# A change to a kernel

A Trainium2 kernel in raw Bass. Each change is traced through the code before it is run; then its result is given, and at the end why.

## The inputs

From the reference program:

~~~python
kernel_name = 'mk_adj_preln_d2_adj_128_7fbbe4'
~~~

The reference program's inputs, by name, type and shape:

~~~text
x: float32 [16, 1024, 128]
adj: float32 [16, 1024, 1024]
nodemask: int32 [16, 1024]
L0_gnn_W0: float32 [128, 128]
L0_gnn_b0: float32 [128]
L0_gnn_W1: float32 [128, 128]
L0_gnn_b1: float32 [128]
L0_gnn_W2: float32 [128, 128]
L0_gnn_b2: float32 [128]
L1_gnn_Wr1: float32 [128, 128]
L1_gnn_Wx1: float32 [128, 128]
L1_gnn_b1: float32 [128]
L1_gnn_g1: float32 [128]
L1_gnn_be1: float32 [128]
L1_gnn_Wr2: float32 [128, 128]
L1_gnn_Wx2: float32 [128, 128]
L1_gnn_b2: float32 [128]
L1_gnn_g2: float32 [128]
L1_gnn_be2: float32 [128]
L1_gnn_Wr3: float32 [128, 128]
L1_gnn_Wx3: float32 [128, 128]
L1_gnn_b3: float32 [128]
L1_gnn_g3: float32 [128]
L1_gnn_be3: float32 [128]
L1_gnn_Wl: float32 [384, 128]
L1_gnn_bl: float32 [128]
~~~

## The kernel

This version passes the check below. Parts that the changes do not touch are left out, as marked.

~~~python
from contextlib import ExitStack
import numpy as np
import concourse.bass as bass
from concourse import mybir
F32 = mybir.dt.float32
F32R = mybir.dt.float32r
F16 = mybir.dt.float16
BF16 = mybir.dt.bfloat16
FP8 = mybir.dt.float8e4
U8 = mybir.dt.uint8
I32 = mybir.dt.int32
ALU = mybir.AluOpType
# ... lines 13 to 15 left out
N = 1024
D = 128
NK = 8
# ... lines 19 to 22 left out
Q = 4
# ... lines 24 to 28 left out
def bc(ap, n):
    return ap.unsqueeze(2).to_broadcast([ap.shape[0], ap.shape[1], n])
def blk(k):
    return slice(k * 128, k * 128 + 128)
# ... lines 33 to 36 left out
def over_rows(row):
    return row.unsqueeze(1).to_broadcast([128, NK, 128])
class Scope:
    def __init__(self, nc, ctx, name, bank=None):
        self.nc, self.ctx, self.name, self.bank, self.taken = nc, ctx, name, bank, 0
    def sb(self, name, shape, dt=F32):
        return self.ctx.enter_context(self.nc.sbuf_tensor(f"{self.name}_{name}", shape, dt))
    def ps(self, name, shape, dt=F32):
        return self.ctx.enter_context(self.nc.psum_tensor(f"{self.name}_{name}", shape, dt))
    def sems(self, names):
        names = names.split()
        if self.bank is None:
            return {n: self.ctx.enter_context(self.nc.semaphore(f"{self.name}_{n}")) for n in names}
        first, self.taken = self.taken, self.taken + len(names)
        assert self.taken <= len(self.bank)
        return dict(zip(names, self.bank[first:]))
# ... lines 53 to 56 left out
        if act:
            block.scalar(act)
        if dve:
            block.vector(dve)
        if pool:
            block.gpsimd(pool)
        if sp:
            block.sync(sp)
def clear(e, bank):
    nums = [s.num for s in bank]
    e.sem_clear(range(nums[0], nums[-1] + 1))
def build(nc, A):
    with ExitStack() as top:
        def sb(name, shape, dt=F32):
            return top.enter_context(nc.sbuf_tensor(name, shape, dt))
        C = {}
        C["ident"] = sb("ident", [128, 128])
        C["ident8"] = sb("ident8", [128, 128], FP8)
# ... lines 75 to 82 stand in the diff
        C["flags"] = sb("flags", [128, 128])
        C["flag"] = sb("flag", [128, 1], I32)
        S = {}
        for n in ("x1", "z1", "z2", "ag1", "ag2"):
            S[n] = nc.dram_tensor(f"scr_{n}", [G, 128, N], F32, kind="Internal").ap()
        S["keep"] = nc.dram_tensor("scr_keep", [G, NK, 128, N], U8, kind="Internal").ap()
        C["bank"] = [[top.enter_context(nc.semaphore(f"bank{b}_{i}")) for i in range(BANK)] for b in range(2)]
        C["adj"] = [sb(f"adj{i}", [128, NK, N]) for i in range(2)]
        setup(nc, A, C)
        layer0(nc, A, C, S)
        unsettled = changed(nc, C)
        with nc.If(unsettled > 0):
            dilate_all(nc, A, C, S)
        C["adj"].append(sb("adj2", [128, NK, N]))
        C["onesf"] = sb("onesf", [128, 128])
        C["W"] = sb("W", [128, 12, 128])
        C["rows"] = sb("rows", [128, 10, 128])
        C["cols"] = sb("cols", [128, 6])
# ... lines 101 to 112 left out
def setup(nc, A, C):
    with ExitStack() as ctx:
        P = Scope(nc, ctx, "s", C["bank"][1])
        S = P.sems("mask ident low upper mine fills")
        mi = P.sb("mi", [128, 128], I32)
        t = P.sb("t", [128, 2, 128])
        def sp(e):
            e.dma_start(mi[:], A["mask"]).then_inc(S["mask"], 16)
            e.wait_ge(S["mask"], 16)
        def pool(e):
            e.memset(C["ident"][:], 0.0).then_inc(S["fills"], 1)
            e.memset(t[:, 0, :], 0.0).then_inc(S["fills"], 1)
            e.wait_ge(S["fills"], 1)
            e.affine_select(out=C["ident"][:], in_=C["ident"][:], compare_op=ALU.not_equal, fill=1.0, base=0,
                            pattern=[[-1, 128]], channel_multiplier=1).then_inc(S["ident"], 1)
            e.wait_ge(S["fills"], 2)
            e.affine_select(out=t[:, 0, :], in_=t[:, 0, :], compare_op=ALU.is_ge, fill=1.0, base=0,
                            pattern=[[-1, 128]], channel_multiplier=1).then_inc(S["low"], 1)
            e.wait_ge(S["ident"], 1)
            e.wait_ge(S["low"], 1)
            e.tensor_tensor(t[:, 1, :], t[:, 0, :], C["ident"][:], ALU.add).then_inc(S["upper"], 1)
# ... lines 134 to 149 stand in the diff
            e.tensor_copy(C["tri"][:], t[:, 0, :], saturate=False)
            e.wait_ge(S["upper"], 1)
            e.tensor_scalar(C["U2"][:, 0:128], t[:, 1, :], 2.0, None, ALU.mult)
            e.tensor_scalar(C["UL"][:, 0:128], t[:, 1, :], 2.0, None, ALU.mult)
        run(nc, dve=dve, pool=pool, sp=sp)
def weights(nc, A, C):
    with ExitStack() as ctx:
        P = Scope(nc, ctx, "w")
        S = P.sems("loads")
        def sp(e):
            e.dma_start(C["W"][:], A["W"]).then_inc(S["loads"], 16)
            e.dma_start(C["rows"][:], A["rows"].partition_broadcast(128)).then_inc(S["loads"], 16)
            e.dma_start(C["cols"][:], A["cols"]).then_inc(S["loads"], 16)
            e.wait_ge(S["loads"], 48)
        def dve(e):
            e.memset(C["onesf"][:], 1.0)
            e.tensor_tensor(C["mf2"][:], C["mf"][:], C["mf"][:], ALU.mult)
        run(nc, dve=dve, sp=sp)
def col8(t, g):
    return t[:, g * NK:g * NK + NK]
class DilationPlan:
# ... lines 171 to 200 left out
    def rowload(self):
        self.out.append(("row", self.rows))
        self.signs.append(("sign", self.rows))
# ... lines 204 to 207 left out
    def stage(self, load, odd, step):
        kind, *a = step
        if self.fills and odd:
# ... lines 211 to 238 left out
def layer0_plan():
# ... lines 240 to 248 left out
    lead, total, done, late = 12, 6 * G * NK, 0, []
    at, width = 0.0, sum(s[0] for s in dil.stages)
    agenda = {}
    def put(halves, steps):
        for h, s in zip(halves, steps):
# ... lines 254 to 258 left out
    for idx in range(2 * NK * 3 * G):
# ... lines 260 to 285 left out
        while done < len(dil.stages) and at * (total - lead) < (idx + 1 - lead) * width:
            flush()
            w, *stage = dil.stages[done]
            late += dil.stage(*stage)
            at += w
            done += 1
    flush()
    out += [("posta", 3 * G - 1), ("postb", 3 * G - 1)]
    for w, *stage in dil.stages[done:]:
        out.extend(dil.stage(*stage))
    return out
def round_of(n, r):
    return PER_QUAD * (n // NK) + sum(ROUNDS[:n % NK]) + r
def lows(n, i):
    return (Q * (NK - 1)) * (n // NK) + Q * (n % NK - 1) + i + 1
def ticks(n, r):
    return 9 * round_of(n, r) + n + (1 if r else 0)
def layer0(nc, A, C, S):
    with ExitStack() as ctx:
# ... lines 305 to 311 stand in the diff
        hT = [P.sb(f"hT{i}", [128, N]) for i in range(2)]
        Hr = [P.sb(f"Hr{i}", [128, NK, 128]) for i in range(2)]
        nh = [P.sb(f"nh{i}", [128, N], F32R) for i in range(2)]
        nl = [P.sb(f"nl{i}", [128, N], F32R) for i in range(2)]
        tmp = P.sb("tmp", [128, NK, 128])
        ew = [P.sb(f"ew{i}", [128, 512]) for i in range(3)]
        acc = [P.ps(f"acc{i}", [128, 512]) for i in range(2)]
        cos = [P.ps(f"cos{i}", [128, 512]) for i in range(2)]
        pp = P.ps("pp", [128, NK, 128])
        lnst, lnmv = P.sb("lnst", [128, NK, 6]), P.sb("lnmv", [128, NK, 2])
        lnsd, lnrs = P.sb("lnsd", [128, NK]), P.sb("lnrs", [128, NK])
        ss, s2, s3, rn = (P.sb(n, [128, NK]) for n in ("rnss", "rns2", "rns3", "rnrn"))
        AT = [P.sb(f"AT{i}", [128, NK, N], FP8) for i in range(Q)]
        R = [P.sb(f"R{i}", [128, NK, N], FP8) for i in range(Q)]
        ats = [P.sb(f"ats{i}", [128, 4, 128]) for i in range(2)]
        af = [P.sb(f"af{i}", [128, 512]) for i in range(3)]
        Ab = [P.sb(f"Ab{i}", [128, N], FP8) for i in range(2 * Q)]
        Au = P.sb("Au", [128, 128], FP8)
# ... lines 330 to 338 stand in the diff
        sm = {n: P.sb(f"sm_{n}", [128, Q]) for n in ("t", "sf", "sc", "va", "h", "b", "c", "b2")}
        Dp = P.ps("D", [128, 2, 512])
        mv4 = C["mv"][:].rearrange("p (g k) -> p g k", k=NK)
        plan = layer0_plan()
        def rank(i):
            return Dp[:, i // 2, (i % 2) * 144:(i % 2) * 144 + 144]
        def fill_of(f):
            quad, r = divmod(f, 2 * Q * NK)
            k, r = divmod(r, 2 * Q)
            return quad, k, r // 2, r % 2
        def row_of(r):
            n, c = divmod(r, 2 * Q)
            return n, c // 2, c % 2
        def sp(e):
            clear(e, C["bank"][1])
            e.dma_start(W[:], A["W"][:, 0:3, :]).then_inc(E["w"], 16)
            e.dma_start(rows[:], A["rows"][0:3, :].partition_broadcast(128)).then_inc(E["w"], 16)
            for kind, *a in plan:
                if kind == "adjload":
# ... lines 358 to 360 left out
                    e.dma_start(adj[g % 2][:, k, :], A["adjT"][g, blk(k), :]).then_inc(E[f"adj{g % 2}{k}"], 16)
# ... lines 362 to 379 left out
                elif kind == "fill":
                    f, = a
                    quad, k, i, h = fill_of(f)
                    if f > 1:
                        e.wait_ge(T["at"], f - 1)
                    e.dma_start(ats[h][:], A["adjT"][quad * Q + i][half(h), blk(k)].rearrange(
                        "(q p) n -> p q n", p=128)).then_inc(T[f"ats{h}"], 16)
                elif kind == "row":
                    r, = a
                    n, i, j = row_of(r)
                    if r > 2:
                        e.wait_ge(T["sign"], r - 2)
                    e.dma_start(af[r % 3][:], A["adj"][n // NK * Q + i, blk(n % NK), half(j)]).then_inc(
                        T[f"af{r % 3}"], 16)
                elif kind == "mask":
                    m, = a
                    e.wait_ge(T["kp"], 2 * m + 2)
                    e.dma_start(S["keep"][m // NK, m % NK], kp[m % 2][:].bitcast(U8)).then_inc(T[f"kps{m % 2}"], 16)
            e.wait_ge(E["xs"], 16 * G)
            e.wait_ge(T["kps0"], 16 * G * NK // 2)
            e.wait_ge(T["kps1"], 16 * G * NK // 2)
        def pool(e):
            for kind, *a in plan:
                if kind == "fill":
                    f, = a
                    quad, k, i, h = fill_of(f)
                    e.wait_ge(T[f"ats{h}"], 16 * (f // 2 + 1))
                    if quad:
                        e.wait_ge(T["wd"], 8 * (8 * (quad - 1) + k) + 2 * i + 2)
                    e.tensor_scalar(AT[i][:, 4 * h:4 * h + 4, blk(k)].bitcast(U8), ats[h][:], 0.0, ONE8,
                                    ALU.is_gt, ALU.mult).then_inc(T["at"], 1)
        def pe(e):
            def transposes(src, done):
                for k in range(NK):
                    t = e.transpose(pp[:, k, :], src(k), C["ident"][:])
                t.then_inc(done, 1)
            def count(i, src):
                e.matmul(rank(i)[:, 0:129], src, C["U2"][:, 0:129], start=True, stop=True).then_inc(T["ct"], 1)
            for kind, *a in plan:
# ... lines 419 to 426 left out
                elif kind == "ha":
# ... lines 428 to 436 left out
                    for k in range(NK):
                        t = e.matmul(pp[:, k, :], hT[g % 2][:, blk(k)], W[:, i, :], start=True, stop=True)
# ... lines 439 to 443 left out
                elif kind == "posta":
# ... lines 445 to 447 left out
                    transposes(lambda k: hT[UNITS[u][0] % 2][:, blk(k)], E["tpost"])
                elif kind == "cos":
# ... lines 450 to 456 left out
                    e.matmul(cos[j][:], n[:, blk(k)], n[:, half(j)], start=True, stop=False)
                    e.matmul(cos[j][:], n[:, blk(k)], m[:, half(j)], start=False, stop=False)
                    e.matmul(cos[j][:], m[:, blk(k)], n[:, half(j)], start=False, stop=True).then_inc(E["cos"], 1)
                elif kind == "agg":
                    idx, = a
                    u, k, j = idx // 16, idx % 16 // 2, idx % 2
                    e.wait_ge(E["ew"], idx + 1)
                    if k == 0 and u:
                        e.wait_ge(E["ev"], 2 * (u - 1) + j + 1)
                    e.matmul(acc[j][:], Hr[u % 2][:, k, :], ew[idx % 3][:], start=(k == 0),
                             stop=(k == NK - 1)).then_inc(E["agg"], 1)
                elif kind == "first":
                    n, i = a
                    quad, k = divmod(n, NK)
                    if k:
                        e.wait_ge(T["low"], lows(n, i))
                    else:
                        e.wait_ge(T["at"], 64 * quad + 8 * k + 2 * i + 2)
                        if quad and i == 0:
# ... lines 476 to 482 stand in the diff
                    n, r = a
                    rr = round_of(n, r)
                    for i in range(Q):
                        if i % 2 == 0:
                            e.wait_ge(T["vr"], Q * rr + i + 2)
                        e.wait_ge(T["sd"], Q * rr + i + 1)
                        count(i, Sd[i][(r + 1) % 2][:])
                elif kind == "wide":
                    n, i, j = a
                    k, K = n % NK, ROUNDS[n % NK]
# ... lines 493 to 508 stand in the diff
                    m, = a
                    quad, i, q = m // 32, m % 32 // NK, m % NK
# ... lines 511 to 517 stand in the diff
                            t = e.matmul(Dp[:, j, blk(b)], R[i][:, 4 * j + b, blk(q)], C["ident8"][:],
                                         start=True, stop=True)
                        t.then_inc(T["tr"], 1)
        def act(e):
            for kind, *a in plan:
                if kind == "lna":
                    g, = a
                    e.wait_ge(E["bag"], NK * (g + 1))
                    e.activation(lnsd[:], lnmv[:, :, 1], ACT.Sqrt, bias=C["eps"][:, 0:1]).then_inc(E["lnsd"], 1)
                elif kind == "lnc":
                    g, = a
                    e.wait_ge(E["tln"], g + 1)
                    if g > 1:
                        e.wait_ge(E["tpost"], g - 1)
                    e.activation(hT[g % 2][:], flat2(pp), ACT.Relu).then_inc(E["relu"], 1)
                elif kind == "hb":
                    u, = a
                    H = Hr[u % 2]
                    e.wait_ge(E["hr"], u + 1)
# ... lines 537 to 553 left out
                                 ACT.Relu if UNITS[u][1] < 2 else ACT.Copy).then_inc(E["ev"], 1)
                elif kind == "sign":
                    r, = a
                    n, i, j = row_of(r)
                    e.wait_ge(T[f"af{r % 3}"], 16 * (r // 3 + 1))
                    if n > 1:
                        e.wait_ge(T["rw"], 8 * (n - 2) + 2 * i + 2)
                    e.activation(Ab[Q * (n % 2) + i][:, half(j)], af[r % 3][:], ACT.Sign,
                                 saturate=False).then_inc(T["sign"], 1)
                elif kind == "rule":
                    n, r = a
                    e.wait_ge(T["ru"], ticks(n, r) + (10 if r == 0 else 9))
                    for i in range(Q):
                        e.activation(vr[:, i, :], rank(i)[:, 0:128], ACT.Abs, bias=sm["b2"][:, i:i + 1],
                                     scale=sm["sc"][:, i:i + 1]).then_inc(T["vr"], 1)
                elif kind == "wide":
                    n, i, j = a
                    c = 8 * n + 2 * i + j
# ... lines 572 to 587 stand in the diff
            base0 = base[:].rearrange("p b i c -> p (b i) c")[:, :, 0]
            for kind, *a in plan:
                if kind == "lna":
                    g, = a
                    x = xt if g == 1 else tmp
                    if g == 1:
                        e.wait_ge(E["xld"], 16)
                    else:
                        e.wait_ge(E["xl"], 16 * max(g, 1))
                    for k in range(NK):
                        e.bn_stats(lnst[:, k, :], x[:, k, :]).then_inc(E["bst"], 1)
                    for k in range(NK):
                        e.wait_ge(E["bst"], NK * g + k + 1)
                        e.bn_aggr(lnmv[:, k, :], lnst[:, k, :]).then_inc(E["bag"], 1)
                elif kind == "lnb":
                    g, = a
                    x = xt if g == 1 else tmp
                    e.wait_ge(E["lnsd"], g + 1)
# ... lines 606 to 609 left out
                    for k in range(NK):
                        t = e.tensor_scalar(tmp[:, k, :], x[:, k, :], lnmv[:, k, 0:1], lnrs[:, k:k + 1],
                                            ALU.subtract, ALU.mult)
# ... lines 613 to 625 left out
                elif kind == "hd":
# ... lines 627 to 630 left out
                    e.tensor_tensor(tmp[:], Hr[u % 2][:], bc(rn[:], 128), ALU.mult).then_inc(E["vn"], 1)
                elif kind == "ho":
                    u, = a
                    e.wait_ge(E["nh"], u + 1)
                    e.tensor_tensor(nl[u % 2][:], flat2(pp), nh[u % 2][:].bitcast(F32), ALU.subtract).then_inc(E["nl"], 1)
# ... lines 636 to 648 left out
                elif kind == "start":
                    n, i = a
                    quad, k = divmod(n, NK)
                    ab = Ab[Q * (n % 2) + i]
                    e.wait_ge(T["at"], 64 * quad + 8 * k + 2 * i + 2)
                    if n and i == 0:
                        e.wait_ge(T["rw"], 8 * n)
                    if k:
                        e.tensor_tensor(AT[i][:, 0:k, blk(k)], AT[i][:, 0:k, blk(k)], R[i][:, 0:k, blk(k)],
                                        ALU.is_gt, saturate=False).then_inc(T["low"], 1)
                    e.wait_ge(T["sign"], 8 * n + 2 * i + 2)
                    if i:
                        e.wait_ge(T["x"], Q * n + i)
                    e.scalar_tensor_tensor(Au[:], ab[:, blk(k)], 0.0, C["tri"][:], ALU.max, ALU.mult,
                                           saturate=False).then_inc(T["au"], 1)
                    e.wait_ge(T["au"], Q * n + i + 1)
                    e.scalar_tensor_tensor(X[i][:], AT[i][:, k, blk(k)], 2.0, Au[:], ALU.mult, ALU.subtract,
                                           saturate=False).then_inc(T["x"], 1)
                elif kind == "rule":
                    n, r = a
                    t0, g0, k = ticks(n, r), n // NK * Q, n % NK
                    mv = mv4[:, g0:g0 + Q, k]
                    e.wait_ge(T["ct"], Q * (round_of(n, r) + 1))
# ... lines 672 to 678 stand in the diff
                    e.wait_ge(T["ru"], t0 + 1)
                    e.tensor_scalar(sm["t"][:], flat4, 0.5, 0.5, ALU.add, ALU.mult).then_inc(T["ru"], 1)
                    e.scalar_tensor_tensor(sm["sc"][:], flat4, 10.5, mv, ALU.is_gt, ALU.mult).then_inc(T["ru"], 1)
                    e.scalar_tensor_tensor(sm["va"][:], flat4, 1.5, mv, ALU.is_gt, ALU.mult).then_inc(T["ru"], 1)
                    e.wait_ge(T["ru"], t0 + 2)
                    e.tensor_scalar(sm["sf"][:], sm["t"][:], MAGIC, MAGIC, ALU.add, ALU.subtract).then_inc(T["ru"], 1)
                    e.wait_ge(T["ru"], t0 + 3)
                    e.tensor_tensor(sm["c"][:], sm["sc"][:], base0, ALU.mult).then_inc(T["ru"], 1)
                    e.wait_ge(T["ru"], t0 + 4)
                    e.scalar_tensor_tensor(sm["h"][:], sm["sc"][:], -4.0, sm["va"][:], ALU.mult, ALU.add).then_inc(T["ru"], 1)
                    e.wait_ge(T["ru"], t0 + 7)
                    e.tensor_tensor(sm["b"][:], sm["sf"][:], sm["h"][:], ALU.mult).then_inc(T["ru"], 1)
                    e.wait_ge(T["ru"], t0 + 8)
                    e.tensor_tensor(sm["b2"][:], sm["b"][:], sm["c"][:], ALU.add).then_inc(T["ru"], 1)
                elif kind == "drop":
                    n, r = a
                    rr = round_of(n, r)
                    if r == 0:
                        e.wait_ge(T["x"], Q * n + Q)
                        if n:
                            e.wait_ge(T["v8"], Q * n)
                    for i in range(Q):
                        e.wait_ge(T["vr"], Q * rr + i + 1)
                        e.scalar_tensor_tensor(Sd[i][(r + 1) % 2][:], vr[:, i, :], sm["sf"][:, i:i + 1], X[i][:],
                                               ALU.is_equal, ALU.is_lt, saturate=False).then_inc(T["sd"], 1)
                elif kind == "check":
                    n, = a
                    rr = round_of(n, ROUNDS[n % NK] - 1)
                    for i in range(Q):
                        c = (n // NK * Q + i) * NK + n % NK
                        if i == 0:
                            e.wait_ge(T["sd"], Q * rr + Q)
                        else:
# ... lines 712 to 717 stand in the diff
                    e.wait_ge(T["av"], c + 1)
                    if quad and k == 0:
                        e.wait_ge(T["kp"], 64 * quad)
                    e.scalar_tensor_tensor(R[i][:, k, half(j)], v[c % 3][:], sm["sf"][:, i:i + 1],
                                           Ab[Q * (n % 2) + i][:, half(j)], ALU.not_equal, ALU.is_lt,
                                           saturate=False).then_inc(T["rw"], 1)
                elif kind == "mask":
                    m, = a
                    quad, i, q = m // 32, m % 32 // NK, m % NK
                    if m > 1:
                        e.wait_ge(T[f"kps{m % 2}"], 16 * (m // 2))
                    for j in range(2):
                        e.wait_ge(T["tr"], 2 * m + j + 1)
                        e.scalar_tensor_tensor(kp[m % 2][:, half(j)], Dp[:, j, :], 0.5, R[i][:, q, half(j)],
                                               ALU.is_lt, ALU.is_gt, saturate=False).then_inc(T["kp"], 1)
        run(nc, pe, act, dve, pool, sp)
def changed(nc, C):
    with ExitStack() as ctx:
        P = Scope(nc, ctx, "n")
        S = P.sems("sums total")
# ... lines 738 to 748 left out
def dilate_all(nc, A, C, S):
    with ExitStack() as ctx:
        P = Scope(nc, ctx, "g", C["bank"][1])
        E = P.sems("load at sign low x rank rule vr sd wd av b1 row tr kp")
        mi, mf, mv = P.sb("mi", [128, NK], I32), P.sb("mf", [128, NK]), P.sb("mv", [128, NK])
        AT, R = P.sb("AT", [128, NK, N], FP8), P.sb("R", [128, NK, N], FP8)
        ats, af = P.sb("ats", [128, NK, 128]), P.sb("af", [128, N])
        Ab, Au, X = P.sb("Ab", [128, N], FP8), P.sb("Au", [128, 128], FP8), P.sb("X", [128, 128], FP8)
        Sd, kp = P.sb("Sd", [128, 128], FP8), P.sb("kp", [128, N], FP8)
        base, cnt, b1 = P.sb("base", [128, 2]), P.sb("cnt", [128, 1]), P.sb("b1", [128, 1])
        vr, v = P.sb("vr", [128, 128], F16), P.sb("v", [128, N], F16)
        sm = {n: P.sb(f"sm_{n}", [128, 1]) for n in ("t", "sf", "sc", "va", "h", "b", "c", "b2")}
        Dp = P.ps("D", [128, 2, 512])
# ... lines 762 to 766 left out
        def rule(e, k, t0):
            m = mv[:, k:k + 1]
            e.tensor_tensor(cnt[:], Dp[:, 0, 128:129], base[:, 1:2], ALU.add).then_inc(E["rule"], 1)
            e.wait_ge(E["rule"], t0 + 1)
            e.tensor_scalar(sm["t"][:], cnt[:], 0.5, 0.5, ALU.add, ALU.mult).then_inc(E["rule"], 1)
            e.scalar_tensor_tensor(sm["sc"][:], cnt[:], 10.5, m, ALU.is_gt, ALU.mult).then_inc(E["rule"], 1)
            e.scalar_tensor_tensor(sm["va"][:], cnt[:], 1.5, m, ALU.is_gt, ALU.mult).then_inc(E["rule"], 1)
            e.wait_ge(E["rule"], t0 + 4)
            e.tensor_scalar(sm["sf"][:], sm["t"][:], MAGIC, MAGIC, ALU.add, ALU.subtract).then_inc(E["rule"], 1)
            e.tensor_tensor(sm["c"][:], sm["sc"][:], base[:, 0:1], ALU.mult).then_inc(E["rule"], 1)
            e.scalar_tensor_tensor(sm["h"][:], sm["sc"][:], -4.0, sm["va"][:], ALU.mult, ALU.add).then_inc(E["rule"], 1)
            e.wait_ge(E["rule"], t0 + 7)
            e.tensor_tensor(sm["b"][:], sm["sf"][:], sm["h"][:], ALU.mult).then_inc(E["rule"], 1)
            e.wait_ge(E["rule"], t0 + 8)
            e.tensor_tensor(sm["b2"][:], sm["b"][:], sm["c"][:], ALU.add).then_inc(E["rule"], 1)
        def removed(e):
            e.wait_ge(E["vr"], 1)
            e.scalar_tensor_tensor(Sd[:], vr[:], sm["sf"][:, 0:1], X[:], ALU.is_equal, ALU.is_lt,
                                   saturate=False).then_inc(E["sd"], 1)
        def ranks(e):
            e.activation(vr[:], Dp[:, 0, 0:128], ACT.Abs, bias=sm["b2"][:, 0:1],
                         scale=sm["sc"][:, 0:1]).then_inc(E["vr"], 1)
        def recount(e):
            e.wait_ge(E["sd"], 1)
            e.matmul(Dp[:, 0, 0:129], Sd[:], C["U2"][:, 0:129], start=True, stop=True).then_inc(E["rank"], 1)
        with nc.Fori(0, G) as g:
            def graph(t):
                return t[bass.ds(g, 1)]
            def prepare(k):
                def sp(e):
                    if k == 0:
                        e.dma_start(mi[:], A["mask"][:, bass.ds(g * NK, NK)]).then_inc(E["load"], 16)
                    e.dma_start(ats[:], graph(A["adjT"]).rearrange("o n m -> (o n) m")[:, blk(k)].rearrange(
                        "(q p) n -> p q n", p=128)).then_inc(E["load"], 16)
                    e.dma_start(af[:], graph(A["adj"]).rearrange("o n m -> (o n) m")[blk(k), :]).then_inc(E["load"], 16)
                    e.wait_ge(E["load"], 48 if k == 0 else 32)
                def pool(e):
                    e.wait_ge(E["load"], 48 if k == 0 else 32)
                    e.tensor_scalar(AT[:, :, blk(k)].bitcast(U8), ats[:], 0.0, ONE8, ALU.is_gt,
                                    ALU.mult).then_inc(E["at"], 1)
                def act(e):
                    e.wait_ge(E["load"], 48 if k == 0 else 32)
                    e.activation(Ab[:], af[:], ACT.Sign, saturate=False).then_inc(E["sign"], 1)
                def dve(e):
                    if k == 0:
                        e.wait_ge(E["load"], 48)
                        e.tensor_copy(mf[:], mi[:]).then_inc(E["low"], 1)
                        e.wait_ge(E["low"], 1)
                        e.tensor_scalar(mv[:], mf[:], 0.0, None, ALU.not_equal)
                stage(act=act, dve=dve, pool=pool, sp=sp)
            def start(k):
                others = [q for q in range(NK) if q != k]
# ... lines 819 to 825 stand in the diff
                    recount(e)
                def act(e):
                    e.wait_ge(E["rule"], 10)
                    ranks(e)
                def dve(e):
                    if k:
                        e.tensor_tensor(AT[:, 0:k, blk(k)], AT[:, 0:k, blk(k)], R[:, 0:k, blk(k)], ALU.is_gt,
                                        saturate=False)
                    e.scalar_tensor_tensor(Au[:], Ab[:, blk(k)], 0.0, C["tri"][:], ALU.max, ALU.mult,
                                           saturate=False).then_inc(E["low"], 1)
                    e.wait_ge(E["low"], 1)
                    e.scalar_tensor_tensor(X[:], AT[:, k, blk(k)], 2.0, Au[:], ALU.mult, ALU.subtract,
                                           saturate=False).then_inc(E["x"], 1)
                    e.wait_ge(E["rank"], 1)
                    e.tensor_copy(base[:], Dp[:, 0, 132:134]).then_inc(E["rule"], 1)
                    e.wait_ge(E["x"], 1)
                    e.wait_ge(E["rule"], 1)
                    rule(e, k, 1)
# ... lines 844 to 855 left out
            def wide(k):
                def pe(e):
                    for j in range(2):
                        for q in range(4 * j, 4 * j + 4):
                            t = e.matmul(Dp[:, j, q * 128 - j * 512:512], Sd[:] if q == k else AT[:, q, blk(k)],
                                         C["UL"][:, 0:512 - (q * 128 - j * 512)], start=(q == 4 * j),
                                         stop=(q == 4 * j + 3), skip_group_check=True)
                        t.then_inc(E["wd"], 1)
                def act(e):
                    e.wait_ge(E["wd"], 1)
                    e.activation(b1[:], Dp[:, 0, 511:512], ACT.Identity, bias=sm["b"][:, 0:1],
                                 scale=sm["sc"][:, 0:1]).then_inc(E["b1"], 1)
                    e.activation(v[:, half(0)], Dp[:, 0, :], ACT.Abs, bias=sm["b"][:, 0:1],
                                 scale=sm["sc"][:, 0:1]).then_inc(E["av"], 1)
                    e.wait_ge(E["wd"], 2)
                    e.wait_ge(E["b1"], 1)
                    e.activation(v[:, half(1)], Dp[:, 1, :], ACT.Abs, bias=b1[:, 0:1],
                                 scale=sm["sc"][:, 0:1]).then_inc(E["av"], 1)
                def dve(e):
                    for j in range(2):
                        e.wait_ge(E["av"], j + 1)
                        e.scalar_tensor_tensor(R[:, k, half(j)], v[:, half(j)], sm["sf"][:, 0:1], Ab[:, half(j)],
                                               ALU.not_equal, ALU.is_lt, saturate=False).then_inc(E["row"], 1)
                stage(pe=pe, act=act, dve=dve)
            def mask(q):
                def pe(e):
                    for j in range(2):
                        for b in range(4):
                            t = e.matmul(Dp[:, j, blk(b)], R[:, 4 * j + b, blk(q)], C["ident8"][:], start=True, stop=True)
                        t.then_inc(E["tr"], 1)
                def dve(e):
                    for j in range(2):
                        e.wait_ge(E["tr"], j + 1)
                        e.scalar_tensor_tensor(kp[:, half(j)], Dp[:, j, :], 0.5, R[:, q, half(j)], ALU.is_lt,
                                               ALU.is_gt, saturate=False).then_inc(E["kp"], 1)
                def sp(e):
                    e.wait_ge(E["kp"], 2)
                    e.dma_start(graph(S["keep"])[:, q].rearrange("o p n -> (o p) n"),
                                kp[:].bitcast(U8)).then_inc(E["load"], 16)
# ... lines 895 to 906 left out
def fold(P, C, stats, l):
    E = P.sems("f_ag f_sd f_rs f_s f_ms f_t f_tb f_pv")
    ag, sd, rs, ms = P.sb("ag", [128, 2]), P.sb("bsd", [128, 1]), P.sb("brs", [128, 1]), P.sb("bms", [128, 1])
# ... lines 910 to 915 left out
    def act(e):
        e.wait_ge(E["f_ag"], 1)
        e.activation(sd[:], ag[:, 1:2], ACT.Sqrt, bias=C["eps"][:, 0:1]).then_inc(E["f_sd"], 1)
    def dve(e, stats_done, count):
# ... lines 920 to 922 left out
        e.reciprocal(rs[:], sd[:]).then_inc(E["f_rs"], 1)
# ... lines 924 to 928 left out
        e.tensor_tensor(t, C["cols"][:, 2 * l - 1:2 * l], ms[:], ALU.subtract).then_inc(E["f_t"], 1)
# ... lines 930 to 936 left out
def layer1_first(nc, A, C, S):
    with ExitStack() as ctx:
        P = Scope(nc, ctx, "b", C["bank"][1])
        E = P.sems("x0 x1 kp0 kp1 " + " ".join(f"adj{s}{c}" for s in range(3) for c in range(4))
# ... lines 941 to 943 left out
        kp = [P.sb(f"kp{i}", [128, NK, N], FP8) for i in range(2)]
# ... lines 945 to 964 left out
        def sp(e):
            def load(n):
# ... lines 967 to 971 left out
                e.dma_start(kp[n % 2][:].bitcast(U8), S["keep"][ORDER[n]].rearrange("k p n -> p k n")).then_inc(
                    E[f"kp{n % 2}"], 16)
# ... lines 974 to 995 left out
        def pe(e):
# ... lines 997 to 1006 left out
            for n in range(G + 1):
# ... lines 1008 to 1023 left out
                if n < G:
# ... lines 1025 to 1027 left out
                    for k in range(NK):
                        t = e.matmul(dp[:, k:k + 1], dsum[n % 2][:, blk(k)], C["onesf"][:, 0:1], start=True, stop=True)
# ... lines 1030 to 1032 left out
                    for k in range(NK):
                        t = e.matmul(p1[:, k, :], aT[:, blk(k)], C["W"][:, 3, :], start=True, stop=True)
# ... lines 1035 to 1037 left out
                    for k in range(NK):
                        t = e.matmul(p2[:, k, :], hT[:, blk(k)], C["W"][:, 4, :], start=True, stop=True)
                    t.then_inc(E["pr2"], 1)
            fold_pe(e)
        def act(e):
            def ln(n):
                e.wait_ge(E["bag"], NK * (n + 1))
                e.activation(lnsd[:], lnmv[:, :, 1], ACT.Sqrt, bias=C["eps"][:, 0:1]).then_inc(E["lnsd"], 1)
# ... lines 1046 to 1050 left out
            for n in range(G + 1):
# ... lines 1052 to 1075 left out
                if n < G:
# ... lines 1077 to 1085 left out
                    for k in range(NK):
                        t = e.activation(z[n % 2][:, k, :], o[n % 2][:, k, :], ACT.Relu, scale=rm[:, k:k + 1])
                    t.then_inc(E["zr"], 1)
            fold_act(e)
        def dve(e):
            def prep(n):
                xb, b, c = x[n % 2], adj[n % 3], kp[n % 2]
# ... lines 1093 to 1101 left out
                for k in range(NK):
                    t = e.tensor_scalar(xb[:, k, :], xb[:, k, :], lnmv[:, k, 0:1], lnrs[:, k:k + 1],
                                        ALU.subtract, ALU.mult)
                t.then_inc(E["lnr"], 1)
                e.wait_ge(E[f"kp{n % 2}"], 16 * (n // 2 + 1))
# ... lines 1107 to 1159 left out
def layer1_second(nc, A, C, S):
    with ExitStack() as ctx:
        P = Scope(nc, ctx, "c2", C["bank"][0])
        E = P.sems("zi0 zi1 zi2 ai0 ai1 ai2 kp0 kp1 kp2 " + " ".join(f"adj{s}{c}" for s in range(3) for c in range(4))
                   + " na mkd mkp ag ev tz zt bs zst0 zst1 a2st0 a2st1 pr1 pr2 c f f2 sq cl nrm rn rm zr")
        adj = C["adj"]
        kp = [P.sb(f"kp{i}", [128, NK, N], FP8) for i in range(3)]
# ... lines 1167 to 1182 left out
        def sp(e):
            def load(p):
# ... lines 1185 to 1191 left out
                if p > 2:
# ... lines 1193 to 1195 left out
                    e.dma_start(kp[s][:].bitcast(U8), S["keep"][g].rearrange("k p n -> p k n")).then_inc(E[f"kp{s}"], 16)
# ... lines 1197 to 1215 left out
        def pe(e):
            for p in range(G + 1):
# ... lines 1218 to 1224 left out
                if p < G:
# ... lines 1226 to 1228 left out
                    for k in range(NK):
                        t = e.matmul(p1[:, k, :], ai[slot(p)][:, blk(k)], C["W"][:, 5, :], start=True, stop=True)
# ... lines 1231 to 1234 left out
                    for k in range(NK):
                        t = e.matmul(p2[:, k, :], zi[slot(p)][:, blk(k)], C["W"][:, 6, :], start=True, stop=True)
# ... lines 1237 to 1250 left out
        def act(e):
            def norm(p):
                e.wait_ge(E[f"zi{slot(p)}"], 16 * (p // 3 + 1))
                e.activation(zi[slot(p)][:], zi[slot(p)][:], ACT.Identity, bias=C["t"][:, 0:1],
                             scale=C["s"][:, 0:1]).then_inc(E["na"], 1)
            norm(0)
            for p in range(G + 1):
# ... lines 1258 to 1264 left out
                if p < G:
# ... lines 1266 to 1274 left out
                    for k in range(NK):
                        t = e.activation(z[p % 2][:, k, :], o[p % 2][:, k, :], ACT.Relu, scale=rm[:, k:k + 1])
# ... lines 1277 to 1287 left out
        def dve(e):
            for p in range(G + 1):
# ... lines 1290 to 1294 left out
                if p < G:
# ... lines 1296 to 1317 left out
                    if p > 2:
                        s = slot(p)
                        e.wait_ge(E[f"kp{s}"], 16 * (p // 3))
                        for q in range(HALF):
                            if q % 2 == 0:
                                e.wait_ge(E[f"adj{s}{q // 2}"], 16 * (p // 3))
                            e.tensor_tensor(adj[s][:, q, :], adj[s][:, q, :], kp[s][:, q, :], ALU.mult).then_inc(E["mkd"], 1)
            fold_dve(e, E["bs"], 2 * G)
        def pool(e):
            for p in range(3, G):
                s = slot(p)
                e.wait_ge(E[f"kp{s}"], 16 * (p // 3))
                for q in range(HALF, NK):
                    if q % 2 == 0:
                        e.wait_ge(E[f"adj{s}{q // 2}"], 16 * (p // 3))
                    e.tensor_tensor(adj[s][:, q, :], adj[s][:, q, :], kp[s][:, q, :], ALU.mult).then_inc(E["mkp"], 1)
        run(nc, pe, act, dve, pool, sp)
def layer1_third(nc, A, C, S):
    with ExitStack() as ctx:
        P = Scope(nc, ctx, "c3", C["bank"][1])
        E = P.sems("zi0 zi1 zi2 ai0 ai1 ai2 yi0 yi1 xi0 xi1 nz ny tz zt bs pr1 pr2 py c f sq cl nrm rn rm zr"
                   " pb tb px out kbias krow ones tr rho")
# ... lines 1340 to 1350 left out
        p1, p2, py, pt = (P.ps(n, [128, NK, 128]) for n in ("p1", "p2", "py", "pt"))
# ... lines 1352 to 1367 left out
        def pe(e):
# ... lines 1369 to 1374 left out
            def turn_rho(n):
# ... lines 1376 to 1379 left out
                e.transpose(pt[0:NK, 0, :], C["rho"][:, n, :], C["ident"][:]).then_inc(E["tr"], 1)
            turn_rho(0)
            for n in range(G):
# ... lines 1383 to 1392 left out
                for k in range(NK):
                    t = e.matmul(p2[:, k, :], zi[s][:, blk(k)], C["W"][:, 8, :], start=False, stop=True,
# ... lines 1395 to 1399 left out
                for k in range(NK):
                    t = e.matmul(p1[:, k, :], ai[s][:, blk(k)], C["W"][:, 7, :], start=True, stop=True)
# ... lines 1402 to 1407 left out
                for k in range(NK):
                    e.matmul(py[:, k, :], yi[n % 2][:, blk(k)], C["W"][:, 9, :], start=True, stop=False,
                             skip_group_check=True)
                    t = e.matmul(py[:, k, :], zi[s][:, blk(k)], C["W"][:, 10, :], start=False, stop=True,
# ... lines 1412 to 1417 left out
        def act(e):
# ... lines 1419 to 1421 left out
            def rho(n):
                e.wait_ge(E["tr"], n + 1)
# ... lines 1424 to 1429 left out
            for n in range(G):
# ... lines 1431 to 1446 left out
                for k in range(NK):
                    t = e.activation(zb[:, k, :], ob[:, k, :], ACT.Relu, scale=rm[:, k:k + 1])
# ... lines 1449 to 1451 left out
        def dve(e):
# ... lines 1453 to 1459 left out
            e.tensor_copy(krow[:], C["rows"][0:NK + 1, 5, :].unsqueeze(1).to_broadcast([NK + 1, NK, 128])).then_inc(
                E["kbias"], 1)
            e.wait_ge(E["kbias"], 1)
            e.tensor_tensor(krow[0:NK], C["rows"][0:NK, 6, :].unsqueeze(1).to_broadcast([NK, NK, 128]),
                            bc(C["ident"][0:NK, 0:NK], 128), ALU.mult).then_inc(E["krow"], 1)
# ... lines 1465 to 1489 left out
        def pool(e):
# ... lines 1491 to 1498 left out
            for n in range(G):
# ... lines 1500 to 1503 left out
                e.tensor_tensor(tb[:], over_rows(C["rows"][:, 9, :]), bc(col8(C["mf"], n), 128),
# ... lines 1505 to 1509 left out
def final(nc, A, C, S):
    with ExitStack() as ctx:
        P = Scope(nc, ctx, "f", C["bank"][0])
        E = P.sems("h p add out")
# ... lines 1514 to 1519 left out
        def pe(e):
            for g in range(G):
# ... lines 1522 to 1524 left out
                for k in range(NK):
                    t = e.matmul(pp[g % 4][:, k, :], C["z3"][g][:, blk(k)], C["W"][:, 11, :], start=True, stop=True)
                t.then_inc(E["p"], 1)
        def act(e):
            for g in range(G):
                e.activation(C["z3"][g], C["z3"][g], ACT.Identity, bias=C["t"][:, 2:3],
                             scale=C["s"][:, 2:3]).then_inc(E["h"], 1)
        def dve(e):
            for g in range(G):
                e.wait_ge(E["p"], g + 1)
                for k in range(NK):
                    t = e.scalar_tensor_tensor(C["part"][g][:, blk(k)], pp[g % 4][:, k, :],
                                               C["mf2"][:, g * NK + k:g * NK + k + 1], C["part"][g][:, blk(k)],
# ... lines 1538 to 1543 left out
    I = {k: np.asarray(v) for k, v in inputs.items()}
# ... lines 1545 to 1571 left out
~~~

## The check

Each version is built for the chip and then run in the instruction-level simulator with its race detector on. The run must end, and the outputs must be finite and agree with the reference within bounds. A version can fail by a data race, a semaphore race, a deadlock, NaN or inf, wrong values, a read of memory that it has not written, or a refusal by the build. The simulator fills memory that was never written with NaN and refuses most reads of bytes that still belong to an earlier tile.

## Change 1, to the kernel above

~~~diff
--- before.py
+++ after.py
@@ -75,8 +75,7 @@
         C["tri"] = sb("tri", [128, 128], FP8)
         C["U2"] = sb("U2", [128, 132], BF16)
         C["UL"] = sb("UL", [128, 512], BF16)
-        C["two1"] = sb("two1", [128, 2], BF16)
-        C["zero1"] = sb("zero1", [128, 2], BF16)
+        C["steps"] = sb("steps", [128, 2, NK, 6], BF16)
         C["eps"] = sb("eps", [128, 1])
         C["mf"] = sb("mf", [128, 128])
         C["mv"] = sb("mv", [128, 128])
@@ -134,16 +133,17 @@
         def dve(e):
             e.memset(C["eps"][:], 1e-5)
             e.memset(C["flags"][:], 0.0)
-            e.memset(C["zero1"][:], 0.0)
-            e.memset(C["two1"][:], 2.0)
+            e.memset(C["steps"][:], 0.0)
             e.memset(C["U2"][:], 1.0)
             e.memset(C["UL"][:], 2.0).then_inc(S["mine"], 1)
             e.wait_ge(S["mask"], 16)
             e.tensor_copy(C["mf"][:], mi[:]).then_inc(S["mine"], 1)
             e.wait_ge(S["mine"], 2)
             e.tensor_scalar(C["mv"][:], C["mf"][:], 0.0, None, ALU.not_equal)
-            e.memset(C["two1"][:, 1:2], 1.0)
-            e.memset(C["zero1"][:, 1:2], 1.0)
+            e.memset(C["steps"][:, 1, :, 0], 2.0)
+            e.memset(C["steps"][:, :, :, 1], 1.0)
+            for g in range(1, 4):
+                e.memset(C["steps"][:, :, 0:2 * g, 2 + g], 2.0)
             e.wait_ge(S["ident"], 1)
             e.tensor_copy(C["ident8"][:], C["ident"][:], saturate=False)
             e.wait_ge(S["low"], 1)
@@ -305,7 +305,7 @@
         P = Scope(nc, ctx, "a", C["bank"][0])
         E = P.sems("w xl xld xs tln relu ph hr sq cl nrm rn vn tnh nh nl cos ew agg ev tpost xadd "
                    "bst bag lnsd lnrs lnr " + " ".join(f"adj{i}{k}" for i in range(2) for k in range(NK)))
-        T = P.sems("ats0 ats1 at af0 af1 af2 sign low au x ct ru vr sd v8 wd av b1 rw tr kp kps0 kps1")
+        T = P.sems("ats0 ats1 at af0 af1 af2 sign low au x ct ru vr sd v8 wd av wb rw tr kp kps0 kps1")
         W, rows = P.sb("W", [128, 3, 128]), P.sb("rows", [128, 3, 128])
         adj = C["adj"]
         xt = P.sb("x", [128, NK, 128])
@@ -330,9 +330,9 @@
         X = [P.sb(f"X{i}", [128, 128], FP8) for i in range(Q)]
         Sd = [[P.sb(f"Sd{i}{j}", [128, 128], FP8) for j in range(2)] for i in range(Q)]
         v8 = P.sb("v8", [128, 128], FP8)
-        base = P.sb("base", [128, 2, 2, 2])
+        base = P.sb("base", [128, 2, 2, 6])
+        wb, own = P.sb("wb", [128, Q, 4]), P.sb("own", [128, Q])
         cnt = P.sb("cnt", [128, 2, 2])
-        b1 = P.sb("b1", [128, Q])
         vr = P.sb("vr", [128, Q, 128], F16)
         v = [P.sb(f"v{i}", [128, 512], F16) for i in range(3)]
         kp = [P.sb(f"kp{i}", [128, N], FP8) for i in range(2)]
@@ -476,7 +476,7 @@
                             e.wait_ge(T["kp"], 64 * quad)
                     others = [q for q in range(NK) if q != k]
                     for q in others:
-                        e.matmul(rank(i)[:, 132:134], AT[i][:, q, blk(k)], (C["two1"] if q < k else C["zero1"])[:],
+                        e.matmul(rank(i)[:, 132:138], AT[i][:, q, blk(k)], C["steps"][:, 1 if q < k else 0, q, 0:6],
                                  start=(q == others[0]), stop=(q == others[-1]))
                     count(i, AT[i][:, k, blk(k)])
                 elif kind == "again":
@@ -493,16 +493,15 @@
                     rr = round_of(n, K - 1)
                     if i == 0:
                         e.wait_ge(T["vr"], Q * rr + (2 if j == 0 else 4))
-                    elif j == 0:
-                        e.wait_ge(T["b1"], Q * n + i)
                     else:
-                        e.wait_ge(T["av"], 8 * n + 2 * i)
+                        e.wait_ge(T["av"], 8 * n + 2 * i - 1 + j)
                     if j == 0:
                         e.wait_ge(T["sd"], Q * rr + i + 1)
                     for q in range(4 * j, 4 * j + 4):
-                        t = e.matmul(Dp[:, j, q * 128 - j * 512:512],
+                        odd, end = q % 2, (q // 2 + 1) * 256 - j * 512
+                        t = e.matmul(Dp[:, j, q * 128 - j * 512:end],
                                      Sd[i][K % 2][:] if q == k else AT[i][:, q, blk(k)],
-                                     C["UL"][:, 0:512 - (q * 128 - j * 512)], start=(q == 4 * j),
+                                     C["UL"][:, 0:128 if odd else 256], start=(q == 4 * j),
                                      stop=(q == 4 * j + 3), skip_group_check=True)
                     t.then_inc(T["wd"], 1)
                 elif kind == "mask":
@@ -511,7 +510,6 @@
                     for j in range(2):
                         if m % 32 == 0:
                             e.wait_ge(T["rw"], 64 * (quad + 1))
-                            e.wait_ge(T["b1"], Q * NK * (quad + 1))
                         else:
                             e.wait_ge(T["kp"], 2 * (m - 1) + j + 1)
                         for b in range(4):
@@ -572,16 +570,12 @@
                     e.wait_ge(T["wd"], c + 1)
                     if c > 2:
                         e.wait_ge(T["rw"], c - 2)
-                    if j:
-                        e.wait_ge(T["b1"], Q * n + i + 1)
-                    e.activation(v[c % 3][:], Dp[:, j, :], ACT.Abs,
-                                 bias=b1[:, i:i + 1] if j else sm["b"][:, i:i + 1],
-                                 scale=sm["sc"][:, i:i + 1]).then_inc(T["av"], 1)
-                    if j == 0:
-                        if n:
-                            e.wait_ge(T["av"], 8 * (n - 1) + 2 * i + 2)
-                        e.activation(b1[:, i:i + 1], Dp[:, 0, 511:512], ACT.Identity, bias=sm["b"][:, i:i + 1],
-                                     scale=sm["sc"][:, i:i + 1]).then_inc(T["b1"], 1)
+                    if i == 0 and j == 0:
+                        e.wait_ge(T["wb"], 4 * (n + 1))
+                    for g in range(2):
+                        t = e.activation(v[c % 3][:, g * 256:g * 256 + 256], Dp[:, j, g * 256:g * 256 + 256], ACT.Abs,
+                                         bias=wb[:, i, 2 * j + g:2 * j + g + 1], scale=sm["sc"][:, i:i + 1])
+                    t.then_inc(T["av"], 1)
         def dve(e):
             Dv = Dp[:, :, 0:288].rearrange("p b (i c) -> p b i c", c=144)
             flat4 = cnt[:].rearrange("p b i -> p (b i)")
@@ -672,7 +666,7 @@
                     if r == 0:
                         if n:
                             e.wait_ge(T["rw"], 8 * n)
-                        e.tensor_copy(base[:], Dv[:, :, :, 132:134]).then_inc(T["ru"], 1)
+                        e.tensor_copy(base[:], Dv[:, :, :, 132:138]).then_inc(T["ru"], 1)
                         t0 += 1
                         e.wait_ge(T["ru"], t0)
                     e.tensor_tensor(cnt[:], Dv[:, :, :, 128], base[:, :, :, 1], ALU.add).then_inc(T["ru"], 1)
@@ -712,6 +706,20 @@
                             e.wait_ge(T["v8"], Q * n + i)
                         e.scalar_tensor_tensor(v8[:], Sd[i][0][:], 1.0, Sd[i][1][:], ALU.mult, ALU.not_equal,
                                                accum_out=C["flags"][:, c:c + 1], saturate=False).then_inc(T["v8"], 1)
+                    flat_base = base[:].rearrange("p b i c -> p (b i) c")
+                    suffix, done = (n % NK) // 2 + 1, 4 * n + 2
+                    e.tensor_tensor(own[:], flat4, flat_base[:, :, 1], ALU.subtract).then_inc(T["wb"], 1)
+                    if suffix < 4:
+                        e.wait_ge(T["wb"], 4 * n + 1)
+                        e.scalar_tensor_tensor(flat_base[:, :, 2 + suffix:6], bc(own[:], 4 - suffix), 2.0,
+                                               flat_base[:, :, 2 + suffix:6], ALU.mult, ALU.add).then_inc(T["wb"], 1)
+                    else:
+                        done = 4 * n + 1
+                    e.wait_ge(T["wb"], done)
+                    e.tensor_tensor(wb[:], flat_base[:, :, 2:6], bc(sm["sc"][:], 4), ALU.mult).then_inc(
+                        T["wb"], 4 * n + 3 - done)
+                    e.wait_ge(T["wb"], 4 * n + 3)
+                    e.tensor_tensor(wb[:], wb[:], bc(sm["b"][:], 4), ALU.add).then_inc(T["wb"], 1)
                 elif kind == "row_out":
                     n, i, j = a
                     c, quad, k = 8 * n + 2 * i + j, n // NK, n % NK
@@ -819,7 +827,7 @@
                 def pe(e):
                     e.wait_ge(E["low"], 1)
                     for q in others:
-                        e.matmul(Dp[:, 0, 132:134], AT[:, q, blk(k)], (C["two1"] if q < k else C["zero1"])[:],
+                        e.matmul(Dp[:, 0, 132:134], AT[:, q, blk(k)], C["steps"][:, 1 if q < k else 0, q, 0:2],
                                  start=(q == others[0]), stop=(q == others[-1]))
                     e.matmul(Dp[:, 0, 0:129], AT[:, k, blk(k)], C["U2"][:, 0:129], start=True,
                              stop=True).then_inc(E["rank"], 1)
~~~

### Trace

1. Hunks in order.
   - `C["two1"]` and `C["zero1"]` give way to `C["steps"]` [128, 2, 8, 6] bf16, 192 B per partition.
   - Setup fills `steps`.
   - Semaphore `b1` is renamed `wb`, so the count is unchanged.
   - `base` grows to 6 columns; `wb` [128,4,4] and `own` [128,4] are new; tile `b1` goes.
   - `first` writes rank columns 132:138.
   - `wide` on PE stops each product at its 256-column pair and waits on `av`.
   - `mask` drops its `b1` wait.
   - ACT `wide` issues two activations with bias from `wb`.
   - `rule` copies 6 columns.
   - `check` computes `wb`.
   - `dilate_all` reads `steps` columns 0:2.

2. Setup writes. The zero fill of `steps` is followed by the `UL` memset, which increments `mine`; the partial memsets come after `e.wait_ge(S["mine"], 2)`. VectorE is a strict FIFO, and the `UL` completion stands behind the zero fill. The later memsets touch column 0 (second half only), column 1, and columns 3, 4, 5, which are disjoint. Column 2 stays 0. Strided bf16 memsets into SBUF carry no PSUM rule.

3. What do the six columns mean? For `q != k`, column 0 holds 2 only in half 1 (`q < k`), column 1 holds 1, and column 2+g holds 2 for q < 2g. The sums are thus twice the count before k, the count of others, and 0 or twice the count in blocks below 2g, block k excluded. Columns 0 and 1 match the old `two1` and `zero1`, so `dilate_all` also gets its old values.

4. Placement in PSUM. `rank(i)` starts at (i % 2) * 144, so 132:138 ends at 138 or 282, inside the 144 stride and the 288 of `Dv`. The group opens at `others[0]` and closes at `others[-1]` before `count` clears bits with its own start; data already summed stays. The rhs begins at (half*8+q)*12 bytes, element aligned.

5. Wide products, j=0. q=0 writes 0:256 with start, q=1 adds 128:256, q=2 writes 256:512 without start, q=3 adds 384:512. Do columns 256:512 keep old sums? The Trainium skill's PSUM page says the first matmul clears written bits over the whole 2 KiB bank, so q=2 overwrites there. For j=1, q=4: offset 0, end 3*256-512=256; q=7: 384:512. `UL` supplies 256 or 128 columns, and its first 128 are the inclusive triangle.

6. Is the bias right? A segment s=2j+g needs sc*(prefix of blocks below 2s)+b. Block k belongs in the prefix when s >= k//2+1, which is `suffix`. With k=0, suffix=1 and columns 3:6 get 2*own; k=3 gives suffix 2, columns 4:6; k=5 gives suffix 3, column 5:6; k=6 and 7 take the other branch. `wb[:, i, 2*j+g]` picks column 2+s. The flattening (b i) equals i in both `cnt` and `base`.

7. Is `own` the count of the matrix used by `wide`? `cnt` at the last rule counts the Sd after drop K-2, while `wide` uses `Sd[K % 2]`, after drop K-1. They differ only when unsettled. Then `v8` compares the two into `C["flags"]` and `dilate_all` recomputes everything. Settled data makes the counts equal.

8. Semaphore `wb`, n=0: own gives 1, wait 1, fused gives 2, wait 2, product gives 3, wait 3, sum gives 4. n=6: own gives 25, `done`=25, product adds 4*6+3-25=2, making 27, then 28. n=7: 29, 31, 32. Only DVE increments it, so no wait has a second source. The increment of 2 on a compute instruction is unusual: the skill's overview says compute semaphores go by 1. It states no refusal for an explicit amount, so some risk of a build error remains.

9. Read-after-write in `check`. `cnt` and `base` were waited through `ru` in `rule`; `sc` is tick t0+3 and `b` t0+8, both covered by the `t0 + 8` wait ahead of `b2`. `own`, `base` and `wb` in place each have a `wb` wait between writer and reader. Shapes are [128,4], [128,4,4-suffix] and [128,4,4], consistent.

10. Overwrites. `wb` for n must follow ACT's reads for n-1. `rule` at r=0 waits `rw` >= 8n, each `rw` follows an `av`, and `check(n)` follows that rule on DVE. The same wait protects `v` and `sc`. The base copy at n+1 follows the `wb` 4n+3 wait, by which the last `base` reader is done.

11. PE against ACT on Dp. i=1, j=0, n=0 now waits `av` >= 1, the read of bank 0 by c=0; i=1, j=1 waits 2, c=1; i=3, j=0 waits 5, c=4. The old `b1` activation, a second bank 0 reader, is gone. `mask` waits `rw` 64(quad+1), which implies every ACT read. Only the second activation increments `av`, and ScalarE's FIFO covers the first. DVE's new code in `check` reads no PSUM.

12. Does the new dependency close a cycle? ACT's first wide waits `wb` 4(n+1), fed by `check(n)`, and `row_out(n)` on DVE waits `av`. If the plan put `check(n)` after a `row_out(n)`, or ahead of it a DVE item needing later ACT work, the queues would stop. The ordering lines of `DilationPlan` are left out. Printed, `check` needs only `sd` of the last drop and its own `v8` and `wb`, nothing from `wide`. The risk stays open.

13. Space in layer0, in bytes. Top tiles: adj 65536 and constants 3792. Layer0: W and rows 3072, x 4096, hT/Hr/nh/nl 32768, tmp 4096, ew 6144, norm small 448, AT and R 65536, ats 4096, af 6144, Ab 8192, Au/X/Sd/v8 1792, base/wb/own/cnt 192, vr 1024, v 3072, kp 2048, sm 128, together 142848. The sum is 212176 against about 212,800, leaving about 650. Rounding about fifteen small tiles to 32 B adds under 300. Later phases gain at most 184 B, but their totals cannot be formed from the printed lines.

14. Weighing. Arithmetic, banks and orders close. The riskiest new access is ACT's read of `wb`, closed by `e.wait_ge(T["wb"], 4 * (n + 1))`, with reuse closed by the `rw` 8n wait. Remaining doubts, in order, are the unseen plan position of `check` (a hang), then the increment of 2 or tight space (a refusal). The forecast is a pass.

Verdict before the run: it passes the check (chance of passing: 77 in 100).

### Result

The version passed the check. It also gave the right result on a Trainium2 chip.

## Why change 1 passed

A near version failed with a data race:

~~~text
RaceCondition: Single-core race (core 0)
READ(a_wb) without proper synchronization with prior op WRITE(a_wb) which is DVE instruction #159, but this READ is only synchronized with DVE instructions through #158.
Prior Instruction I-14724 : DVE Memset wait:S[bank0_60]>=3 out=[dt.float32@a_wb_set:[[16, 128], [4, 4]]] mode=Const constant=0 
Current Instruction I-14725 : DVE TensorTensor out=[dt.float32@a_wb_set:[[16, 128], [1, 16]]] in=[dt.float32@a_wb_set:[[16, 128], [1, 16]], dt.float32@a_sm_b_set:[[4, 128], [1, 4], [0, 4]]] op=AluOpType.add  update:S[bank0_60]++1
~~~

From that version to this one (the hunks that bear on the fault; 3 others are left out):

~~~diff
--- before.py
+++ after.py
@@ -331,6 +331,6 @@
         Sd = [[P.sb(f"Sd{i}{j}", [128, 128], FP8) for j in range(2)] for i in range(Q)]
         v8 = P.sb("v8", [128, 128], FP8)
-        base = P.sb("base", [128, 2, 2, 5])
-        wb = P.sb("wb", [128, Q, 4])
+        base = P.sb("base", [128, 2, 2, 6])
+        wb, own = P.sb("wb", [128, Q, 4]), P.sb("own", [128, Q])
         cnt = P.sb("cnt", [128, 2, 2])
         vr = P.sb("vr", [128, Q, 128], F16)
@@ -708,17 +708,17 @@
                                                accum_out=C["flags"][:, c:c + 1], saturate=False).then_inc(T["v8"], 1)
                     flat_base = base[:].rearrange("p b i c -> p (b i) c")
-                    suffix, t0 = (n % NK) // 2 + 1, 4 * n
-                    e.tensor_tensor(wb[:, :, 0], flat4, flat_base[:, :, 1], ALU.subtract).then_inc(T["wb"], 1)
-                    e.wait_ge(T["wb"], t0 + 1)
+                    suffix, done = (n % NK) // 2 + 1, 4 * n + 2
+                    e.tensor_tensor(own[:], flat4, flat_base[:, :, 1], ALU.subtract).then_inc(T["wb"], 1)
                     if suffix < 4:
-                        e.scalar_tensor_tensor(flat_base[:, :, 1 + suffix:5], wb[:, :, 0:1].to_broadcast([128, Q, 4 - suffix]),
-                                               2.0, flat_base[:, :, 1 + suffix:5], ALU.mult, ALU.add).then_inc(T["wb"], 1)
-                        e.wait_ge(T["wb"], t0 + 2)
-                        e.tensor_tensor(wb[:, :, 1:4], flat_base[:, :, 2:5], bc(sm["sc"][:], 3), ALU.mult).then_inc(T["wb"], 1)
+                        e.wait_ge(T["wb"], 4 * n + 1)
+                        e.scalar_tensor_tensor(flat_base[:, :, 2 + suffix:6], bc(own[:], 4 - suffix), 2.0,
+                                               flat_base[:, :, 2 + suffix:6], ALU.mult, ALU.add).then_inc(T["wb"], 1)
                     else:
-                        e.tensor_tensor(wb[:, :, 1:4], flat_base[:, :, 2:5], bc(sm["sc"][:], 3), ALU.mult).then_inc(T["wb"], 2)
-                    e.wait_ge(T["wb"], t0 + 3)
-                    e.memset(wb[:, :, 0], 0.0)
-                    e.tensor_tensor(wb[:, :, 0:4], wb[:, :, 0:4], bc(sm["b"][:], 4), ALU.add).then_inc(T["wb"], 1)
+                        done = 4 * n + 1
+                    e.wait_ge(T["wb"], done)
+                    e.tensor_tensor(wb[:], flat_base[:, :, 2:6], bc(sm["sc"][:], 4), ALU.mult).then_inc(
+                        T["wb"], 4 * n + 3 - done)
+                    e.wait_ge(T["wb"], 4 * n + 3)
+                    e.tensor_tensor(wb[:], wb[:], bc(sm["b"][:], 4), ALU.add).then_inc(T["wb"], 1)
                 elif kind == "row_out":
                     n, i, j = a
~~~

The easiest place to break is the chain of dependent DVE steps on `wb` in `check`. In this version `e.tensor_tensor(wb[:], flat_base[:, :, 2:6], bc(sm["sc"][:], 4), ALU.mult)` writes all four columns and carries the increment to 4n+3. `e.wait_ge(T["wb"], 4 * n + 3)` then stands before the sum that reads them. Column 2 of `base` is 0 because `steps` column 2 is zero-filled and never set afterwards, so the product itself supplies the zero prefix. `own` is a separate tile, so no column of `wb` has to be cleaned afterwards.

The near version kept the own count in `wb[:, :, 0]` and cleared it with `e.memset(wb[:, :, 0], 0.0)` after its wait for `t0 + 3`. That memset incremented nothing, and the sum read `wb[:, :, 0:4]` at once. The message names exactly this pair: Memset I-14724, waiting for 3 (so n=0), and TensorTensor I-14725, synchronized only through DVE instruction #158 while the memset is #159.

The deciding rule comes from the message, and the Trainium skill's Vector engine page agrees: queue order on DVE does not make a read after a write safe without a semaphore. The near version on a chip: not run.

The trace in hindsight. The forecast was right. Step 9 decided it: each of `own`, `base` and `wb` has a `wb` wait between writer and reader. Step 10 says too much where it says of the `rw` 8n wait "The same wait protects `v` and `sc`". For `v` that wait reaches only from one n to the next, through the `wb` 4(n+1) wait on ACT. Within one n the slots `v[c % 3]` are reused, and there ACT's `if c > 2: e.wait_ge(T["rw"], c - 2)` protects them. `sc` is covered by that wait from one n to the next as stated; between the rounds of one n, DVE's `vr` waits in `drop` cover it. The recounts hold: 25, 27, 28 and 29, 31, 32 in step 8; `av` 1, 2 and 5 in step 11; 142848 and 212176 bytes in step 13. Step 12 rested on left-out plan lines. The result settles three open doubts: no hang from the place of `check`, no refusal of the increment of 2, and enough space.

To carry over. When a change adds a chain of small dependent DVE instructions, check that every writer of each column read, a column-clearing memset included, is covered before the reader: for example by a wait for its own increment or for that of a later compute instruction on the same engine (made by the reader's engine, or by another engine whose later signal the reader's engine waits for), or by an explicit drain. A wait for an earlier writer of the same tile does not cover a later one.
